# A change to a kernel

A Trainium2 kernel in raw Bass. Each change is traced through the code before it is run; then its result is given, and at the end why.

## The inputs

The reference program's inputs, by name, type and shape:

~~~text
L0_attn_x: float32 [16, 512, 128]
L0_attn_qkv_w: float32 [384, 128]
L0_attn_qkv_b: float32 [384]
L0_attn_proj_w: float32 [128, 128]
L0_attn_proj_b: float32 [128]
L0_ffn_router_w: float32 [160, 128]
L0_ffn_expert_bias: float32 [160]
L0_ffn_w_gate: float32 [160, 64, 128]
L0_ffn_w_down: float32 [160, 128, 64]
L0_ffn_w_gate_shared: float32 [64, 128]
L0_ffn_w_down_shared: float32 [128, 64]
L0_c: float32 [16, 128]
L0_wmod: float32 [128, 768]
~~~

## The kernel

This version passes the check below. Parts that the changes do not touch are left out, as marked.

~~~python
from contextlib import ExitStack
import concourse.bass as bass
import concourse.mybir as mybir
from concourse.alu_op_type import AluOpType as ALU
F32, BF16, I32, U32 = mybir.dt.float32, mybir.dt.bfloat16, mybir.dt.int32, mybir.dt.uint32
ACT = mybir.ActivationFunctionType
AX = mybir.AxisListType
P = 128
NB, S, D = 16, 512, 128
NT = S // P
H, HD = 16, 8
NE, TOPK, INTER = 160, 8, 64
NPAGE = NE + NB * S * TOPK // P
# ... lines 14 to 29 left out
class Events:
    def __init__(self, sem, names):
        self.sem, self.names, self.k = sem, names, 0
    def done(self, ins, name):
        assert self.names[self.k % len(self.names)] == name, (name, self.names[self.k % len(self.names)])
        self.k += 1
        ins.then_inc(self.sem, 1)
    def wait(self, eng, name, n):
        wait(eng, self.sem, n * len(self.names) + self.names.index(name) + 1)
def wait(eng, sem, value):
    if not isinstance(value, int) or value > 0:
        eng.wait_ge(sem, value)
    if not isinstance(value, int) and eng.engine == mybir.EngineType.SP:
        apart(eng)
def apart(eng):
    eng.nop(nofuse=True)
def merge(*streams):
    timed = []
    for order, (steps, start, end, *lag) in enumerate(streams):
        share = (end - start) / len(steps)
        for k, step in enumerate(steps):
            for j, (name, f) in enumerate(step.items()):
                at = start + share * (k + 0.5 + j * (lag[0] if lag else 0.9) / max(len(step) - 1, 1))
                timed.append((at, order, k, j, {name: f}))
# ... lines 54 to 58 left out
def build(nc, x, wts, bvec, brow, wexp, wds, const, constb, out):
    with ExitStack() as ctx:
        def sb(name, shape, dt=F32):
            return ctx.enter_context(nc.sbuf_tensor(name, shape, dt))
        def sem(name):
            return ctx.enter_context(nc.semaphore(name))
# ... lines 65 to 70 left out
        nw = wts.shape[1]
        w_all = sb("w_all", [P, nw])
        col = {}
        at = 0
        for name, width in (("wq", D), ("wqr", D), ("wk", D), ("wkr", D), ("wv", D), ("wp", D), ("rw", NE),
                            ("wmod", 6 * D), ("cT", NB), ("wgs", INTER), ("bq", 1), ("bqr", 1), ("bk", 1),
                            ("bkr", 1), ("bp", 1)):
            col[name] = w_all[:, at:at + width]
            at += width
        assert at == nw
# ... lines 81 to 112 left out
        stat = sb("stat", [P, NT, 6])
        mv = sb("mv", [P, NT, 2])
        var = sb("var", [P, NT])
        rstd = sb("rstd", [P, NT])
        xn = sb("xn", [P, NT, D])
        hT = sb("hT", [P, S])
        rot_a = sb("rot_a", [P, S])
        rot_b = sb("rot_b", [P, S])
        full = sb("full", [P, S])
        rest = sb("rest", [P, S])
        part = {"q": sb("q_part", [P, 3, S], BF16), "k": sb("k_part", [P, 3, S], BF16)}
        rmax = sb("rmax", [P, 2, 8, NT])
        rmax_rest = sb("rmax_rest", [P, 64])
        rmax_part = sb("rmax_part", [P, 3, 64], BF16)
        rmax_T = sb("rmax_T", [64, 3 * P], BF16)
        oT = sb("oT", [P, 2, S])
        rden = sb("rden", [P, NT, 4])
        onorm = sb("onorm", [P, NT, D])
        on_att = sb("on_att", [P, 2, S])
        onT, att = on_att[:, 0, :], on_att[:, 1, :]
        stat2 = sb("stat2", [P, NT, 6])
        mv2 = sb("mv2", [P, NT, 2])
        var2 = sb("var2", [P, NT])
        rstd2 = sb("rstd2", [P, NT])
        xn2 = sb("xn2", [P, NT, D])
        h2T = sb("h2T", [P, S])
        h2 = sb("h2", [P, NT, D])
        logit = sb("logit", [P, NT, NE])
        free_rows = sb("free_rows", [P, GRP, D])
# ... lines 142 to 147 stand in the diff
        pos_s = sb("pos_s", [P, NT * TOPK], U32)
        pos_all = sb("pos_all", [P, NB, NT * TOPK], U32)
        wts_all = sb("wts_all", [P, NB, NT * TOPK])
        step_p = sb("step_p", [P, 2, NE])
        place = xn2[:, :, :].rearrange("p t d -> p (t d)")[:, 0:2 * NE].rearrange("p (t k) -> p t k", k=NE)
        junk = on_att[:, :, :].rearrange("p a t -> p (a t)").bitcast(BF16)[:, 0:TOPK * NE] \
            .rearrange("p (k e) -> p k e", k=TOPK)
        page_bc = sb("page_bc", [P, 2, NE])
        rows = sb("rows", [1, 2, NE])
        filled = sb("filled", [1, NE], BF16)
        fill = sb("fill", [1, NE])
        total = sb("total", [1, NE])
        total_i = sb("total_i", [1, NE], I32)
        full_i = sb("full_i", [1, NE], I32)
        newp = sb("newp", [1, NE])
        endp = sb("endp", [1, NE])
        cur = sb("cur", [1, NE])
        curd = sb("curd", [1, NE])
        nextp = sb("nextp", [1, 1])
        bank = [ctx.enter_context(nc.psum_tensor(f"bank{i}", [P, 512], F32)) for i in range(8)]
        MX, ST, PV, MA, MB = bank[0:2], bank[2:5], bank[5], bank[6], bank[7]
        s_const, s_x, s_zero, s_set, s_zfill, s_rest = (
            sem(n) for n in ("s_const", "s_x", "s_zero", "s_set", "s_zfill", "s_rest"))
        s_modd, s_modp, s_moda = sem("s_modd"), sem("s_modp"), sem("s_moda")
        pre_d = Events(sem("pre_d"), ["stats", "aggr", "var", "xn", "q_a", "q_b", "q", "k_a", "k_b", "k", "v"])
        pre_g = Events(sem("pre_g"), ["rstd", "q_rest", "q_3", "k_rest", "k_3"])
        pre_a = Events(sem("pre_a"), ["hT", "q_1", "q_2", "k_1", "k_2"])
        pre_p = Events(sem("pre_p"), ["T", "q_a", "q_b", "k_a", "k_b", "v"])
        s_store = {"q": sem("s_store_q"), "k": sem("s_store_k")}
        s_mxp, s_mxd = sem("s_mxp"), sem("s_mxd")
        fin_d = Events(sem("fin_d"), ["m1", "rest", "m2", "m3"])
        s_finp, s_fina, s_mstore = sem("s_finp"), sem("s_fina"), sem("s_mstore")
        s_ldm = [sem(f"s_ldm{c}") for c in range(4)]
        s_lde = [sem(f"s_lde{c}") for c in range(4)]
        s_exp, s_exa = sem("s_exp"), sem("s_exa")
# ... lines 183 to 194 stand in the diff
        SETDONE = 9
        def plain_rows(e, n):
            for d, src in ((qd, zerob), (kd, oneb)):
                e.dma_start(d[bass.ds(n, 1), :, MAXROW:64].rearrange("o a r (g t) -> (r g) (o a) t", t=S),
                            src[:, :].rearrange("p (o t) -> p o t", o=1).broadcast_to([P, 2, S])).then_inc(s_rest, 16)
        setup = [
            {"sp": lambda e: [
                e.dma_start(xr[:, 0:NT, :], x[0].rearrange("(t p) d -> p t d", p=P)).then_inc(s_x, 16),
                e.dma_start(w_all[:, :], wts).then_inc(s_const, 16),
                e.dma_start(c_all[:, :], const).then_inc(s_const, 16),
                e.dma_start(cb_all[:, :], constb).then_inc(s_const, 16),
                e.dma_start(bv_bc[:, :], bvec.partition_broadcast(P)).then_inc(s_const, 16),
                e.dma_start(eb_row[:, :], brow).then_inc(s_const, 16),
                e.dma_start(wds_sb[:, :], wds).then_inc(s_const, 16),
                e.wait_ge(s_set, 2),
                plain_rows(e, 0),
                e.wait_ge(s_x, 16),
                e.dma_start(xr[:, NT:2 * NT, :], x[1].rearrange("(t p) d -> p t d", p=P)).then_inc(s_x, 16)]},
            {"pool": lambda e: [
                e.memset(v_ext[:, :, :, :], 0.0).then_inc(s_zero, 1),
                e.wait_ge(s_zero, 1),
                e.memset(v_ext[:, :, :, HD:HD + 1], 1.0).then_inc(s_zero, 1)],
             "dve": lambda e: [
                e.memset(zerob[:, :], 0.0).then_inc(s_set, 1),
                e.memset(oneb[:, :], 1.0).then_inc(s_set, 1),
                e.memset(mhalf[:, :], -0.5).then_inc(s_set, 1),
                e.memset(ones_row[:, :], 1.0).then_inc(s_set, 1),
                e.memset(zero_row[:, :], 0.0).then_inc(s_set, 1),
                e.memset(fill[:, :], 0.0).then_inc(s_set, 1),
# ... lines 224 to 229 left out
            {"dve": lambda e: [e.wait_ge(s_moda, 1),
                               e.tensor_scalar(sig_c[:, :], sig_c[:, :], 1.0, None, ALU.add).then_inc(s_modd, 1),
# ... lines 232 to 234 left out
                               e.tensor_tensor(silu_c[:, :], sig_c[:, :], col["cT"], ALU.mult).then_inc(s_modd, 1)]},
# ... lines 236 to 238 left out
            {"dve": lambda e: [
# ... lines 240 to 242 left out
                e.tensor_scalar(gsign[:, :, :], mod[:, 2::3, :], 0.0, 2.0, ALU.is_ge, ALU.mult).then_inc(s_modd, 1),
                e.tensor_scalar(gneg[:, :, :], mod[:, 2::3, :], -1.0, 0.25, ALU.mult, ALU.max).then_inc(s_modd, 1),
# ... lines 245 to 247 left out
                e.scalar_tensor_tensor(out=mod[:, 2::3, :], in0=gsign[:, :, :], scalar=-1.0, in1=gabs[:, :, :],
                                       op0=ALU.add, op1=ALU.mult).then_inc(s_modd, 1),
                e.tensor_scalar(mod[:, 1::3, :], mod[:, 1::3, :], 1.0, None, ALU.add).then_inc(s_modd, 1),
                e.wait_ge(s_modd, 9),
                e.tensor_scalar(ga_bp[:, :], mod[:, 2, :], col["bp"], None, ALU.mult).then_inc(s_modd, 1)]},
        ]
        MODDONE = 10
        def xtile(n, t):
            return xr[:, bass.ds(n * NT + t, 1), :].rearrange("p o d -> p (o d)")
        def seq(n):
            return xr[:, bass.ds(n * NT, NT), :]
        def mcol(j, n):
            return mod[:, j, bass.ds(n, 1)]
# ... lines 261 to 265 left out
        Z0 = (NE // GRP + S * TOPK // P // GRP) // ZG
        ZN = S * TOPK // P // GRP // ZG
        def clear(e, z):
            dst = pages[bass.ds(z * (ZG * GRP * P), ZG * GRP * P), :].rearrange("(b p r) c -> p b (r c)", b=ZG, p=P)
            src = free_rows[:, :, :].rearrange("p (o r) c -> p o (r c)", o=1).broadcast_to([P, ZG, GRP * D])
# ... lines 271 to 275 left out
        def pre(n):
            steps = []
            def ln(e):
# ... lines 279 to 281 left out
                apart(e)
                for t in range(NT):
                    last = e.bn_stats(stat[:, t, :], xtile(n, t))
                pre_d.done(last, "stats")
                pre_d.wait(e, "stats", n)
                apart(e)
                for t in range(NT):
                    last = e.bn_aggr(mv[:, t, :], stat[:, t, :])
                pre_d.done(last, "aggr")
                pre_d.wait(e, "aggr", n)
                pre_d.done(e.tensor_scalar(var[:, :], mv[:, :, 1], EPS, None, ALU.add), "var")
            def rs(e):
                pre_d.wait(e, "var", n)
                if isinstance(n, int) and n == 0:
                    e.wait_ge(s_set, 3)
                pre_g.done(e.tensor_tensor(rstd[:, :], var[:, :], mhalf[:, :], ALU.pow), "rstd")
            steps.append({"dve": ln, "pool": rs})
            def norm(e):
                pre_g.wait(e, "rstd", n)
                pre_p.wait(e, "T", n - 1)
                for t in range(NT):
                    last = e.tensor_scalar(xn[:, t, :], xtile(n, t), mv[:, t, 0:1], rstd[:, t:t + 1],
                                           ALU.subtract, ALU.mult)
                pre_d.done(last, "xn")
            def tr(e):
                pre_d.wait(e, "xn", n)
# ... lines 308 to 310 left out
                for t in range(NT):
                    last = e.transpose(MA[:, t * P:(t + 1) * P], xn[:, t, :], ident)
# ... lines 313 to 318 left out
            for w, prev in (("q", None), ("k", "q")):
# ... lines 320 to 325 left out
                def rope_a(e, w=w):
# ... lines 327 to 329 left out
                    pre_d.done(e.scalar_tensor_tensor(out=rot_a[:, :], in0=MA[:, :], scalar=col["b" + w], in1=cosT,
                                                      op0=ALU.add, op1=ALU.mult), w + "_a")
# ... lines 332 to 334 left out
                def rope_b(e, w=w):
                    pre_p.wait(e, w + "_b", n)
                    pre_d.done(e.scalar_tensor_tensor(out=rot_b[:, :], in0=MA[:, :], scalar=col["b" + w + "r"],
                                                      in1=sinT, op0=ALU.add, op1=ALU.mult), w + "_b")
                def turned(e, w=w):
                    pre_d.wait(e, w + "_b", n)
                    pre_g.wait(e, "k_rest" if w == "q" else "q_rest", n - 1 if w == "q" else n)
                    pre_d.done(e.tensor_tensor(full[:, :], rot_a[:, :], rot_b[:, :], ALU.add), w)
# ... lines 343 to 358 left out
                def store(e, w=w):
                    pre_g.wait(e, w + "_3", n)
                    stacks = (qd if w == "q" else kd)[bass.ds(n, 1)].rearrange("o a r (g t) -> (o a) r g t", t=S)
                    for first, parts in (Q_RUNS if w == "q" else K_RUNS):
                        m = len(parts)
                        for par in range(2):
                            dst = stacks[par, first * 8:(first + m) * 8].rearrange("(s r) g t -> (r g) s t", s=m)
                            src = part[w][par * 64:(par + 1) * 64, parts[0]:parts[0] + (1 if w == "q" else m), :]
                            e.dma_start(dst, src.broadcast_to([64, m, S]) if w == "q" and m > 1 else src) \
# ... lines 368 to 379 left out
            def v_keep(e):
                pre_p.wait(e, "v", n)
                pre_d.done(e.tensor_tensor(
                    vh[:, bass.ds(n, 1), :].rearrange("p o (t d) -> p (o t) d", d=D),
                    MA[:, :].rearrange("p (t d) -> p t d", d=D),
                    bv_bc[:, :].rearrange("p (o d) -> p o d", o=1).broadcast_to([P, NT, D]), ALU.add), "v")
# ... lines 386 to 405 left out
        def max_unit(n, g):
# ... lines 407 to 423 left out
            def reduce(e):
# ... lines 425 to 427 left out
                apart(e)
                for h, i, c0 in pieces:
                    last = e.tensor_tensor_reduce(
                        out=masked[:, g % 2, c0:c0 + (i + 1) * P], in0=MX[g % 2][:, c0:c0 + (i + 1) * P],
                        in1=mask_w[:, S - (i + 1) * P:S], scale=1.0, scalar=NEG, op0=ALU.add, op1=ALU.max,
# ... lines 433 to 435 left out
        def max_end(n):
            def split(e):
                flat = rmax[:, :, :, :].rearrange("p a h i -> p (a h i)")
                e.wait_ge(s_mxd, (n + 1) * 4 * UNITS)
                wait(e, s_finp, n)
                fin_d.done(e.tensor_scalar(rmax_part[:, 0, :], flat, -1.0, None, ALU.mult), "m1")
                fin_d.wait(e, "m1", n)
                fin_d.done(e.scalar_tensor_tensor(out=rmax_rest[:, :], in0=flat, scalar=-1.0,
                                                  in1=rmax_part[:, 0, :], op0=ALU.mult, op1=ALU.subtract), "rest")
# ... lines 445 to 450 left out
            def turn(e):
                fin_d.wait(e, "m3", n)
                apart(e)
# ... lines 454 to 456 left out
            def keep(e):
# ... lines 458 to 460 left out
            def store(e):
                wait(e, s_fina, n + 1)
                for par in range(2):
                    dst = qd[bass.ds(n, 1), par].rearrange("o r t -> (o r) t")[MAXROW:MAXROW + 3, :]
# ... lines 465 to 467 left out
            return {"dve": split, "pe": turn, "act": keep, "sp": store}
        def stack(d, n, c):
            return d[bass.ds(n, 1)].rearrange("o a r t -> (o a r) t")[:, 2 * c * S:(2 * c + 2) * S]
# ... lines 471 to 481 left out
        def exp_unit(n, g):
# ... lines 483 to 495 left out
            def hide(e, pick, at, width):
# ... lines 497 to 500 left out
                over = late[rows_, at:at + width]
                if m == 2:
                    over = over.rearrange("p (m q) -> p m q", m=1).broadcast_to([P // 2, 2, width])
# ... lines 504 to 528 left out
        def attend(n):
            def pv(c):
                def vx(e):
# ... lines 532 to 535 left out
                    e.activation(v_ext[:, :, 4 * c:4 * c + 4, 0:HD],
                                 vh[:, bass.ds(n, 1), :].rearrange("p o (t h d) -> p (o t) h d", t=NT, d=HD)
# ... lines 538 to 559 left out
                def norm(e):
# ... lines 561 to 567 left out
                    e.tensor_tensor(onorm[:, :, 32 * c:32 * c + 32].rearrange("p t (g d) -> p t g d", g=4),
                                    heads[:, :, :, 0:HD],
                                    rden[:, :, :].rearrange("p t (g o) -> p t g o", o=1)
                                    .broadcast_to([P, NT, 4, HD]), ALU.mult).then_inc(s_on, 1)
# ... lines 572 to 591 left out
                        todo.extend(pv(c))
            while todo_m or todo_e:
                gm, ge = [], []
                if todo_m and (not both or len(todo_m) > 4 * UNITS - LEAD):
                    gm, todo_m = todo_m[:2], todo_m[2:]
                elif todo_m:
                    gm, todo_m, ge, todo_e = todo_m[:1], todo_m[1:], todo_e[:1], todo_e[1:]
                else:
                    ge, todo_e = todo_e[:2], todo_e[2:]
                units_m, units_e = [max_unit(nm, g) for g in gm], [exp_unit(ne, g) for g in ge]
                step = {"pe": pair(*units_m, *units_e)}
                if units_m:
                    step["dve"] = lambda e, us=units_m: [u[3](e) for u in us]
                if units_e:
                    step["act"] = lambda e, us=units_e: [u[3](e) for u in us]
                steps.append(step)
                m_loads(gm)
                e_after(ge)
                if gm and not todo_m:
                    steps.append(max_end(nm))
                    steps.extend(exp_loads(nm, (0,)))
            return steps + todo + (exp_loads(nm, (1,)) if nm is not None else [])
        def scatter(e, n, t, k):
            if t == 0 and k == 0:
                post_d.wait(e, "pos_s", n)
                post_a.wait(e, "h2", n)
                wait(e, s_zfill, 16 * (Z0 + ZN * n))
                apart(e)
            e.indirect_dma_start(
# ... lines 621 to 626 stand in the diff
            def on_turn(e):
                e.wait_ge(s_on, 4 * (n + 1))
                A_.wait(e, "h2", n - 1)
                for t in range(NT):
                    last = e.transpose(MB[:, t * P:(t + 1) * P], onorm[:, t, :], ident)
# ... lines 632 to 638 stand in the diff
                A_.wait(e, "onT", n)
                P_.done(e.matmul(MB[:, :], col["wp"], onT, start=True, stop=True), "proj")
            def gate(e):
                P_.wait(e, "proj", n)
                A_.done(e.activation(att, MB[:, :], ACT.Identity, bias=ga_bp[:, bass.ds(n, 1)],
                                     scale=mcol(2, n)), "att")
            steps.append({"pe": proj, "act": gate})
            def att_turn(e):
                A_.wait(e, "att", n)
                for t in range(NT):
                    last = e.transpose(MB[:, t * P:(t + 1) * P], att[:, t * P:(t + 1) * P], ident)
                P_.done(last, "attT")
            def residual(e):
                P_.wait(e, "attT", n)
                D_.done(e.tensor_tensor(seq(n), seq(n), MB[:, :].rearrange("p (t d) -> p t d", d=D), ALU.add), "x1")
            def measure(e):
                D_.wait(e, "x1", n)
                apart(e)
                for t in range(NT):
                    last = e.bn_stats(stat2[:, t, :], xtile(n, t))
                D_.done(last, "stats")
                D_.wait(e, "stats", n)
                apart(e)
                for t in range(NT):
                    last = e.bn_aggr(mv2[:, t, :], stat2[:, t, :])
                D_.done(last, "aggr")
                D_.wait(e, "aggr", n)
                D_.done(e.tensor_scalar(var2[:, :], mv2[:, :, 1], EPS, None, ALU.add), "var")
            def rs(e):
                D_.wait(e, "var", n)
                G_.done(e.tensor_tensor(rstd2[:, :], var2[:, :], mhalf[:, :], ALU.pow), "rstd")
            steps += [{"pe": att_turn, "dve": residual}, {"dve": measure, "pool": rs}]
            def norm(e):
                G_.wait(e, "rstd", n)
                for t in range(NT):
                    last = e.tensor_scalar(xn2[:, t, :], xtile(n, t), mv2[:, t, 0:1], rstd2[:, t:t + 1],
                                           ALU.subtract, ALU.mult)
                D_.done(last, "xn")
            def turn(e):
                D_.wait(e, "xn", n)
                for t in range(NT):
                    last = e.transpose(MB[:, t * P:(t + 1) * P], xn2[:, t, :], ident)
                P_.done(last, "h2T")
            def modulate(e):
                P_.wait(e, "h2T", n)
                A_.done(e.activation(h2T[:, :], MB[:, :], ACT.Identity, bias=mcol(3, n), scale=mcol(4, n)), "h2T")
                wait(e, s_vx, 4 * (n + 1))
                A_.done(e.activation(vh[:, bass.ds(n, 1), :].rearrange("p o t -> p (o t)"), MB[:, :],
                                     ACT.Identity, bias=mcol(3, n), scale=mcol(4, n)), "h2T_keep")
            steps.append({"dve": norm, "pe": turn, "act": modulate})
            for half in range(2):
                def route(e, half=half):
                    A_.wait(e, "h2T_keep" if half == 0 else "log0", n)
                    for k in range(2):
                        t = 2 * half + k
                        e.matmul(MB[:, k * NE:(k + 1) * NE], ones_row[:, :], eb_row[:, :], start=True, stop=False)
                        last = e.matmul(MB[:, k * NE:(k + 1) * NE], h2T[:, t * P:(t + 1) * P], col["rw"],
                                        start=False, stop=True)
                    P_.done(last, f"log{half}")
                def route_keep(e, half=half):
                    P_.wait(e, f"log{half}", n)
                    if half == 0:
                        D_.wait(e, "cut", n - 1)
                    A_.done(e.activation(logit[:, 2 * half:2 * half + 2, :],
                                         MB[:, 0:2 * NE].rearrange("p (t k) -> p t k", k=NE), ACT.Identity),
                            f"log{half}")
                steps.append({"pe": route, "act": route_keep})
            def top(e):
                A_.wait(e, "log1", n)
                apart(e)
# ... lines 709 to 717 stand in the diff
            def choose(e):
                D_.wait(e, "cut", n)
                P_.wait(e, "z1", n - 1)
                D_.done(e.tensor_scalar(chosen[:, :, :], logit_cut[:, :, :], NEG, None, ALU.is_equal), "chosen")
            def count(e):
                D_.wait(e, "chosen", n)
# ... lines 724 to 733 stand in the diff
                D_.done(e.tensor_scalar(sg[:, :, :], sg[:, :, :], 1.0, None, ALU.add), "w1")
                D_.wait(e, "w1", n)
                D_.done(e.reciprocal(sg[:, :, :], sg[:, :, :]), "w2")
                D_.wait(e, "w2", n)
                D_.done(e.tensor_reduce(sg_sum[:, :], sg[:, :, :], AX.X, ALU.add), "w3")
                D_.wait(e, "w3", n)
                D_.done(e.tensor_scalar(sg_sum[:, :], sg_sum[:, :], 1e-9, None, ALU.add), "w4")
                D_.wait(e, "w4", n)
                D_.done(e.reciprocal(sg_sum[:, :], sg_sum[:, :]), "w5")
            steps.append({"act": sig, "dve": weigh})
            paging = (
                ("total", lambda e: e.tensor_tensor(total[:, :], fill[:, :], MB[0:1, 0:NE], ALU.add)),
                ("total_i", lambda e: e.tensor_scalar(total_i[:, :], total[:, :], float(P - 1), None, ALU.add)),
                ("full_i", lambda e: e.tensor_scalar(full_i[:, :], total_i[:, :], 7, None, ALU.logical_shift_right)),
                ("newp", lambda e: e.tensor_scalar(newp[:, :], full_i[:, :], -1.0, 0.0, ALU.add, ALU.max)),
                ("endp", lambda e: e.tensor_tensor_scan(endp[:, :], newp[:, :], zero_row[:, :], nextp[:, :],
                                                        ALU.add, ALU.add)),
                ("curd0", lambda e: e.tensor_tensor(curd[:, :], endp[:, :], newp[:, :], ALU.subtract)),
                ("jump0", lambda e: e.tensor_tensor(rows[:, 0, :], curd[:, :], cur[:, :], ALU.subtract)),
                ("jump", lambda e: e.tensor_scalar(rows[:, 0, :], rows[:, 0, :], float(P), -float(P), ALU.mult, ALU.add)),
                ("openrow", lambda e: e.tensor_scalar(rows[:, 1, :], cur[:, :], float(P), float(P), ALU.mult, ALU.add)),
                ("filled", lambda e: e.tensor_scalar(filled[:, :], fill[:, :], -float(P), None, ALU.add)),
                ("fill", lambda e: e.scalar_tensor_tensor(out=fill[:, :], in0=newp[:, :], scalar=-float(P),
                                                          in1=total[:, :], op0=ALU.mult, op1=ALU.add)),
                ("curd1", lambda e: e.scalar_tensor_tensor(out=curd[:, :], in0=endp[:, :], scalar=-1.0, in1=cur[:, :],
                                                           op0=ALU.add, op1=ALU.subtract)),
                ("curd2", lambda e: e.scalar_tensor_tensor(out=curd[:, :], in0=newp[:, :], scalar=0.0, in1=curd[:, :],
                                                           op0=ALU.is_gt, op1=ALU.mult)),
                ("cur", lambda e: e.tensor_tensor(cur[:, :], cur[:, :], curd[:, :], ALU.add)),
# ... lines 763 to 777 left out
                                 start=True, stop=True), "bc")
            def spread_keep(e):
                P_.wait(e, "bc", n)
                D_.wait(e, "place1", n - 1)
                A_.done(e.activation(page_bc[:, :, :].rearrange("p a k -> p (a k)"), MB[:, 0:2 * NE],
                                     ACT.Identity), "bc")
            def ends_store(e):
                D_.wait(e, "endp", n)
                e.dma_start(ends_d[:, bass.ds(n * NE, NE)], endp[:, :]).then_inc(s_ends, 16)
            for k in range(0, len(paging), 3):
                steps.append({"dve": lambda e, k=k: [page_op(e, kk) for kk in range(k, min(k + 3, len(paging)))]})
            steps.append({"pe": spread, "act": spread_keep, "sp": ends_store})
            for half in range(2):
                def rank(e, half=half):
                    if half == 0:
                        A_.wait(e, "bc", n)
                    else:
                        D_.wait(e, "zs0", n)
                    for k in range(2):
                        dst = MB[:, k * NE:(k + 1) * NE]
                        e.matmul(dst, onesb[0:1, :], filled[:, :], start=True, stop=False)
                        for t in range(2 * half + k):
                            e.matmul(dst, onesb, chosen[:, t, :], start=False, stop=False)
                        last = e.matmul(dst, upper, chosen[:, 2 * half + k, :], start=False, stop=True)
                    P_.done(last, f"z{half}")
                def where(e, half=half):
                    z = MB[:, 0:2 * NE].rearrange("p (t k) -> p t k", k=NE)
                    wide = [page_bc[:, a:a + 1, :].broadcast_to([P, 2, NE]) for a in range(2)]
                    P_.wait(e, f"z{half}", n)
                    A_.wait(e, "bc", n)
# ... lines 808 to 814 stand in the diff
                def pick(e, half=half):
                    D_.wait(e, f"place{half}", n)
                    apart(e)
                    for k in range(2):
# ... lines 819 to 825 stand in the diff
                    last = e.transpose(MB[:, t * P:(t + 1) * P], h2T[:, t * P:(t + 1) * P], ident)
                P_.done(last, "h2")
            def back_keep(e):
                P_.wait(e, "h2", n)
                wait(e, s_scat, 16 * NT * TOPK * n)
                A_.done(e.activation(h2[:, :, :], MB[:, :].rearrange("p (t d) -> p t d", d=D), ACT.Identity), "h2")
            steps.append({"pe": back, "act": back_keep})
            def keep(e):
                D_.wait(e, "pos1", n)
                wait(e, s_scat, 16 * NT * TOPK * n)
# ... lines 836 to 846 stand in the diff
        def turn_a(i, ex_=True, pre_=True, mx_=True, post_=True, scat_=True):
            streams = []
            if ex_ or mx_:
                streams.append((core(i if ex_ else None, i + 1 if mx_ else None), 0.0, 0.97, 0.95))
            if ex_:
                streams.append((exp_loads(i, (2,)), 0.27, 0.27))
                streams.append((exp_loads(i, (3,)), 0.52, 0.52))
            if isinstance(i, int) and i <= 0:
                streams.append((first_clears()[(0, 1, 5)[i + 2]:(1, 5, Z0)[i + 2]], 0.2, 0.9))
                if i > -2:
                    streams.append((x_loads(2, 4) if i == -1 else x_loads(4, 9) + x_loads(9, NB), 0.1, 0.6))
            else:
                streams.append((clears(i), 0.3, 0.7))
            if pre_ and not (isinstance(i, int) and i == -2):
                streams.append(([{"sp": lambda e: plain_rows(e, i + 2)}], 0.05, 0.05))
            if pre_:
                streams.append((pre(i + 2), 0.0, 0.85))
                streams.append((max_loads(i + 2, (0, 1)), 0.93, 0.96))
            if post_:
                streams.append((post(i - 1), 0.0, 0.97))
            if scat_:
                streams.append((scatters(i - 2), 0.0, 0.8))
            return merge(*streams)
        small = sb("small", [P, 4, PCOL])
        tab = qm[0:1, :, :, :].rearrange("p a h t -> p (a h t)").bitcast(I32)[:, 0:PCOL * P]
        table_i = sb("table_i", [P, PCOL], I32)
        arena = prob[:, :, :].rearrange("p a b -> p (a b)")
        ends_bc = arena[:, 0:NB * NE]
        ends_junk = arena[:, NB * NE:4 * NB * NE].bitcast(BF16).rearrange("p (c e) -> p c e", c=PCOL)
        w_in = arena[:, 0:4 * GRP * WROW].rearrange("p (g j w) -> p g j w", g=4, j=GRP)
# ... lines 877 to 883 left out
        y8 = vh[:, :, :].rearrange("p n t -> p (n t)").rearrange("p (i k d) -> p i k d", i=TILES, k=TOPK)
        o_sb = oT[:, :, :].rearrange("p a t -> p (a t)").rearrange("p (i d) -> p i d", d=D)
        s_wl = [sem(f"s_wl{g}") for g in range(4)]
        s_xl = [sem(f"s_xl{g}") for g in range(4)]
        s_ys = [sem(f"s_ys{g}") for g in range(4)]
        s_T, s_XT, s_G, s_H, s_Y, s_YD, s_YA = (sem(n) for n in ("s_T", "s_XT", "s_G", "s_H", "s_Y", "s_YD", "s_YA"))
        LAST = NB - 1
        table = [
# ... lines 892 to 895 left out
            {"dve": lambda e: [
                e.wait_ge(s_tab, 16),
                post_d.wait(e, "wts", LAST),
                [e.tensor_scalar(ends_junk[:, c, :], ends_bc, page_no[:, c:c + 1], 0.0, ALU.is_le, ALU.add,
                                 accum_out=small[:, 0, c:c + 1]) for c in range(PCOL)],
                [e.tensor_scalar(junk[:, c, 0:NB], ends_bc.rearrange("p (n k) -> p n k", k=NE)[:, :, NE - 1],
                                 page_no[:, c:c + 1], 0.0, ALU.is_le, ALU.add,
                                 accum_out=small[:, 1, c:c + 1]) for c in range(PCOL)][-1].then_inc(s_tabd, 1),
                e.wait_ge(s_tabd, 1),
                e.scalar_tensor_tensor(out=small[:, 2, :], in0=small[:, 1, :], scalar=-float(NE), in1=small[:, 0, :],
                                       op0=ALU.mult, op1=ALU.add).then_inc(s_tabd, 1),
# ... lines 907 to 910 left out
                e.tensor_tensor(small[:, 0, :], small[:, 0, :], small[:, 3, :], ALU.mult).then_inc(s_tabd, 1),
                e.wait_ge(s_tabd, 5),
                e.tensor_tensor(small[:, 0, :], small[:, 0, :], small[:, 2, :], ALU.add).then_inc(s_tabd, 1),
                e.wait_ge(s_tabd, 6),
                e.tensor_scalar(table_i[:, :], small[:, 0, :], float(P), float((NE - 1) * P), ALU.mult, ALU.min)
# ... lines 916 to 924 left out
        s_gbd, s_gbp, s_gba = (sem(n) for n in ("s_gbd", "s_gbp", "s_gba"))
        s_shu, s_sha, s_shd, s_shg, s_shx = (sem(n) for n in ("s_shu", "s_sha", "s_shd", "s_shg", "s_shx"))
        ones_sq = xn[:, 0, :]
        diag4 = xn2[:, :, :]
        def gate_step(q):
            def dg(e):
                if q == 0:
                    pre_p.wait(e, "v", LAST)
# ... lines 933 to 935 left out
                for a in range(4):
                    last = e.tensor_scalar(diag4[:, a, :], ident, mod[:, 5, 4 * q + a:4 * q + a + 1], None, ALU.mult)
                last.then_inc(s_gbd, 1)
            def mm(e):
                if q == 0:
                    post_a.wait(e, "h2", LAST)
# ... lines 942 to 956 left out
        def shared():
            steps = []
            for n in range(NB):
# ... lines 960 to 976 left out
                def add(e, n=n, b=b):
# ... lines 978 to 981 left out
                    e.tensor_tensor(sh_tmp[b].rearrange("p (t d) -> p t d", d=D),
                                    bank[2 * b + 1][:, :].rearrange("p (t d) -> p t d", d=D),
                                    gb_bc[:, n:n + 1, :].broadcast_to([P, NT, D]), ALU.mult).then_inc(s_shg, 1)
                    e.wait_ge(s_shg, n + 1)
                    e.tensor_tensor(seq(n), seq(n), sh_tmp[b].rearrange("p (t d) -> p t d", d=D), ALU.add) \
                     .then_inc(s_shx, 1)
                steps.append({"pe": up, "act": act})
                steps.append({"pe": down, "dve": add})
            return [steps[0]] + [st for n in range(1, NB) for st in (steps[2 * n], steps[2 * n - 1])] + [steps[-1]]
        TX, GT, YP = bank[0:2], bank[2:4], [bank[4:6], bank[6:8]]
        def b_rows(d, G):
            return d[bass.ds(G * GRP * P, GRP * P), :].rearrange("(j p) d -> p j d", p=P)
        def b_load(e, k):
            _, wrow = nc.values_load_multi_w_load_instructions(
                tab[0:1, bass.ds(k * 4 * GRP, 4 * GRP)], engines=[mybir.EngineType.SP],
                min_val=0, max_val=(NE - 1) * P,
                skip_runtime_bounds_check_because="every entry is a count, at least 0, and cut at the last expert")
            def weights(g):
                for j in range(GRP):
                    e.dma_start(w_in[:, g, j, :], wexp[bass.ds(wrow[g * GRP + j], P), :]).then_inc(s_wl[g], 16)
            def rows_in(g):
                e.dma_start(x_in[:, g, :, :], b_rows(pages, 4 * k + g)).then_inc(s_xl[g], 16)
            if isinstance(k, int) and k == 0:
                for g in range(4):
                    weights(g)
                e.wait_ge(s_scat, 16 * NT * TOPK * NB)
# ... lines 1008 to 1015 left out
        def y_store(e, k, g):
# ... lines 1017 to 1019 left out
            apart(e)
            e.dma_start(b_rows(results, G), y_sb[:, g, :, :]).then_inc(s_ys[g], 16)
        def b_steps(k, which):
            steps = []
            for g in which:
# ... lines 1025 to 1036 left out
                def gate(e, G=G - 1, g=(g - 1) % 4, loads=k + 1 if g >= 1 else k):
# ... lines 1038 to 1040 left out
                    for j in range(GRP):
                        half = 64 * (j % 2)
                        last = e.matmul(GT[g % 2][half:half + 64, (j // 2) * P:(j // 2 + 1) * P],
# ... lines 1044 to 1050 left out
                def down(e, G=G - 2, g=(g - 2) % 4):
# ... lines 1052 to 1054 left out
                    for j in range(GRP):
                        half = 64 * (j % 2)
                        last = e.matmul(YP[g % 2][j % 2][:, (j // 2) * D:(j // 2 + 1) * D],
                                        h_g[g % 2][half:half + 64, (j // 2) * P:(j // 2 + 1) * P],
                                        w_in[half:half + 64, g, j, INTER:WROW], start=True, stop=True)
# ... lines 1060 to 1086 left out
        s_gt = [sem(f"s_gt{i}") for i in range(TILES)]
        s_o = [sem(f"s_o{i}") for i in range(TILES)]
        sum_d = Events(sem("sum_d"), ["mul", "sum", "gate", "fin"])
        def gathers(e, n):
# ... lines 1091 to 1093 left out
            for t in range(NT):
                i, T = (n * NT + t) % TILES, n * NT + t
                sum_d.wait(e, "sum", T - TILES)
                for k in range(TOPK):
                    e.indirect_dma_start(
                        out=y8[:, i, k, :], out_offset=None, in_=results[0:ready * 4 * GRP * P, :],
                        in_offset=bass.IndirectOffsetOnAxis(ap=pos_all[:, n, t * TOPK + k:t * TOPK + k + 1], axis=0),
                    ).then_inc(s_gt[i], 16)
        def combine(e, m, i):
            n, t, T = 2 * m + i // 4, i % 4, TILES * m + i
            weights = wts_all[:, bass.ds(n, 1), t * TOPK:(t + 1) * TOPK].rearrange("p o (k c) -> p (o k) c", c=1)
            e.wait_ge(s_gt[i], 16 * TOPK * (m + 1))
            sum_d.done(e.tensor_tensor(y8[:, i, :, :], y8[:, i, :, :], weights.broadcast_to([P, TOPK, D]), ALU.mult), "mul")
            sum_d.wait(e, "mul", T)
            wait(e, s_o[i], 16 * m)
            sum_d.done(e.tensor_reduce(o_sb[:, i, :], y8[:, i, :, :].rearrange("p k d -> p d k"), AX.X, ALU.add), "sum")
            sum_d.wait(e, "sum", T)
            sum_d.done(e.tensor_tensor(o_sb[:, i, :], o_sb[:, i, :],
                                       gb_bc[:, bass.ds(n, 1), :].rearrange("p o d -> p (o d)"), ALU.mult), "gate")
            sum_d.wait(e, "gate", T)
            sum_d.done(e.tensor_tensor(o_sb[:, i, :], o_sb[:, i, :], xtile(n, t), ALU.add), "fin")
        def put(e, m, i):
            sum_d.wait(e, "fin", TILES * m + i)
            e.dma_start(out[bass.ds(2 * m + i // 4, 1), (i % 4) * P:(i % 4 + 1) * P, :].rearrange("o p d -> p (o d)"),
                        o_sb[:, i, :]).then_inc(s_o[i], 16)
        def body(e, name, m):
            ks = [LONE + BPT * m + q for q in range(BPT)]
            if name == "sp":
                for q, k in enumerate(ks):
                    if not isinstance(m, int):
                        if q == 0:
                            put(e, m - 1, q)
                        put(e, m - 1, q + 1)
                    b_load(e, k)
            if name in ("pe", "act", "dve"):
                steps = [st for k in ks for st in b_steps(k, range(4))]
                for at, step in enumerate(steps):
                    run(name, e, [step])
                    if name == "dve" and at % 7 in (3, 6):
                        combine(e, m, 2 * (at // 7) + (at % 7 == 6))
        def experts(e, name):
            if name == "sp":
                for k in range(2):
# ... lines 1137 to 1142 stand in the diff
                with e.Fori(2, LONE) as k:
                    run(name, e, b_steps(k, range(4)))
            if name == "pool":
                e.wait_ge(s_shd, NB)
                for n in range(NB):
                    gathers(e, n)
            else:
                body(e, name, 0)
                with e.Fori(1, BODIES) as m:
                    body(e, name, m)
            if name == "sp":
                for g in range(4):
                    y_store(e, NGRP // 4 - 1, g)
                for i in range(TILES):
                    put(e, BODIES - 1, i)
                with e.Fori(BODIES, NB // 2) as m:
                    for i in range(TILES):
                        put(e, m, i)
                for i in range(TILES):
                    e.wait_ge(s_o[i], 16 * NB // 2)
            if name in ("pe", "dve", "act"):
                run(name, e, b_steps(NGRP // 4, range(2)))
            if name == "dve":
                with e.Fori(BODIES, NB // 2) as m:
                    for i in range(TILES):
                        combine(e, m, i)
        def program(name):
            def f(e):
                run(name, e, setup)
# ... lines 1172 to 1192 left out
def kernel(L0_attn_x, L0_attn_qkv_w, L0_attn_qkv_b, L0_attn_proj_w, L0_attn_proj_b, L0_ffn_router_w,
# ... lines 1194 to 1206 left out
    wts = np.concatenate([
# ... lines 1208 to 1225 left out
    arrays = {"x": a(L0_attn_x), "wts": wts, "bvec": bv, "brow": a(L0_ffn_expert_bias)[None, :],
# ... lines 1227 to 1234 left out
~~~

## The check

Each version is built for the chip and then run in the instruction-level simulator with its race detector on. The run must end, and the outputs must be finite and agree with the reference within bounds. A version can fail by a data race, a semaphore race, a deadlock, NaN or inf, wrong values, a read of memory that it has not written, or a refusal by the build. The simulator fills memory that was never written with NaN and refuses most reads of bytes that still belong to an earlier tile.

## Change 1, to the kernel above

~~~diff
--- before.py
+++ after.py
@@ -142,6 +142,9 @@
         logit_cut = on_att[:, :, :].rearrange("p a t -> p (a t)")[:, 0:NT * NE].rearrange("p (t k) -> p t k", k=NE)
         chosen = sb("chosen", [P, NT, NE], BF16)
         v8 = sb("v8", [P, NT, TOPK])
+        i8 = sb("i8", [P, NT, TOPK], U32)
+        j8 = sb("j8", [P, NT, TOPK], U32)
+        hit = sb("hit", [P, NT, TOPK, TOPK])
         pos8 = sb("pos8", [P, NT, TOPK])
         sg = sb("sg", [P, NT, TOPK])
         sg_sum = sb("sg_sum", [P, NT])
@@ -183,12 +186,12 @@
         s_pv, s_ov, s_ot, s_rd, s_on, s_vx = (sem(n) for n in ("s_pv", "s_ov", "s_ot", "s_rd", "s_on", "s_vx"))
         post_p = Events(sem("post_p"), ["onT", "proj", "attT", "h2T", "log0", "log1", "cnt", "bc", "z0", "z1", "h2"])
         post_a = Events(sem("post_a"), ["onT", "att", "h2T", "h2T_keep", "log0", "log1", "sig", "bc", "h2"])
-        post_d = Events(sem("post_d"), ["x1", "stats", "aggr", "var", "xn", "v8", "cut", "chosen",
+        post_d = Events(sem("post_d"), ["x1", "stats", "aggr", "var", "xn", "v8", "i8", "cut", "chosen",
                                         "w1", "w2", "w3", "w4", "w5", "total", "total_i", "full_i", "newp", "endp",
                                         "curd0", "jump0", "jump", "openrow", "filled", "fill", "curd1", "curd2", "cur", "nextp",
-                                        "step0", "zs0", "place0", "pos0", "step1", "zs1", "place1", "pos1",
-                                        "pos_s", "pos_all", "wts"])
-        post_g = Events(sem("post_g"), ["rstd"])
+                                        "step0", "zs0", "place0", "pos0", "at0", "step1", "zs1", "place1", "pos1", "at1",
+                                        "pos_s", "pos_all", "wts", "same"])
+        post_g = Events(sem("post_g"), ["rstd", "hit", "four", "two", "wts"])
         s_scat = sem("s_scat")
         s_ends = sem("s_ends")
         s_tab, s_tabd, s_tabp = sem("s_tab"), sem("s_tabd"), sem("s_tabp")
@@ -621,6 +624,10 @@
                 out=pages, in_=h2[:, t, :], in_offset=None,
                 out_offset=bass.IndirectOffsetOnAxis(ap=pos_s[:, t * TOPK + k:t * TOPK + k + 1], axis=0),
             ).then_inc(s_scat, 16)
+        def over_rank(a):
+            return a[:, :, :].rearrange("p t (k o) -> p t k o", o=1).broadcast_to([P, NT, TOPK, TOPK])
+        def over_place(a):
+            return a[:, :, :].rearrange("p t (o k) -> p t o k", o=1).broadcast_to([P, NT, TOPK, TOPK])
         def post(n):
             steps = []
             P_, A_, D_, G_ = post_p, post_a, post_d, post_g
@@ -632,7 +639,7 @@
                 P_.done(last, "onT")
             def on_keep(e):
                 P_.wait(e, "onT", n)
-                D_.wait(e, "pos1", n - 1)
+                D_.wait(e, "at1", n - 1)
                 A_.done(e.activation(onT, MB[:, :], ACT.Identity), "onT")
             steps.append({"pe": on_turn, "act": on_keep})
             def proj(e):
@@ -709,9 +716,13 @@
                 for t in range(NT):
                     last = e.max(v8[:, t, :], logit[:, t, :])
                 D_.done(last, "v8")
-            def cut(e):
+            def top_at(e):
                 D_.wait(e, "v8", n)
                 apart(e)
+                for t in range(NT):
+                    last = e.max_index(i8[:, t, :], v8[:, t, :], logit[:, t, :])
+                D_.done(last, "i8")
+            def cut(e):
                 for t in range(NT):
                     last = e.match_replace(logit_cut[:, t, :], v8[:, t, :], logit[:, t, :], NEG)
                 D_.done(last, "cut")
@@ -724,10 +735,10 @@
                 for t in range(NT):
                     last = e.matmul(MB[0:1, 0:NE], onesb[:, 0:1], chosen[:, t, :], start=(t == 0), stop=(t == NT - 1))
                 P_.done(last, "cnt")
-            steps += [{"dve": top}, {"dve": cut}, {"dve": choose, "pe": count}]
+            steps += [{"dve": top}, {"dve": top_at}, {"dve": cut}, {"dve": choose, "pe": count}]
             def sig(e):
                 D_.wait(e, "v8", n)
-                D_.wait(e, "wts", n - 1)
+                G_.wait(e, "hit", n - 1)
                 A_.done(e.activation(sg[:, :, :], v8[:, :, :], ACT.Exp, scale=-1.0), "sig")
             def weigh(e):
                 A_.wait(e, "sig", n)
@@ -808,7 +819,7 @@
                     D_.done(e.scalar_tensor_tensor(out=step_p[:, :, :], in0=z, scalar=TAKEN, in1=wide[0],
                                                    op0=ALU.is_ge, op1=ALU.mult), f"step{half}")
                     if half == 1:
-                        D_.wait(e, "pos0", n)
+                        D_.wait(e, "at0", n)
                     D_.done(e.tensor_tensor(place[:, :, :], z, wide[1], ALU.add), f"zs{half}")
                     D_.wait(e, f"zs{half}", n)
                     D_.done(e.tensor_tensor(place[:, :, :], place[:, :, :], step_p[:, :, :], ALU.add), f"place{half}")
@@ -819,7 +830,14 @@
                         last = e.max(pos8[:, 2 * half + k, :], place[:, k, :])
                     D_.done(last, f"pos{half}")
                 steps.append({"pe": rank, "dve": where})
+                def pick_at(e, half=half):
+                    D_.wait(e, f"pos{half}", n)
+                    apart(e)
+                    for k in range(2):
+                        last = e.max_index(j8[:, 2 * half + k, :], pos8[:, 2 * half + k, :], place[:, k, :])
+                    D_.done(last, f"at{half}")
                 steps.append({"dve": pick})
+                steps.append({"dve": pick_at})
             def back(e):
                 D_.wait(e, "zs1", n)
                 for t in range(NT):
@@ -836,11 +854,25 @@
                 D_.done(e.tensor_scalar(pos_s[:, :], pos8[:, :, :].rearrange("p t k -> p (t k)"), -TAKEN, None, ALU.add), "pos_s")
                 D_.done(e.tensor_scalar(pos_all[:, bass.ds(n, 1), :].rearrange("p o k -> p (o k)"),
                                         pos8[:, :, :].rearrange("p t k -> p (t k)"), -TAKEN, None, ALU.add), "pos_all")
-                D_.done(e.scalar_tensor_tensor(
-                    out=wts_all[:, bass.ds(n, 1), :].rearrange("p o (t k) -> p (o t) k", k=TOPK), in0=sg[:, :, :], scalar=2.5,
+                D_.done(e.scalar_tensor_tensor(out=sg[:, :, :], in0=sg[:, :, :], scalar=2.5,
                     in1=sg_sum[:, :].rearrange("p (t o) -> p t o", o=1).broadcast_to([P, NT, TOPK]),
                     op0=ALU.mult, op1=ALU.mult), "wts")
-            steps.append({"dve": keep})
+                G_.wait(e, "hit", n - 1)
+                G_.wait(e, "wts", n - 1)
+                D_.wait(e, "at1", n)
+                D_.done(e.tensor_tensor(hit[:, :, :, :], over_rank(j8), over_place(i8), ALU.is_equal), "same")
+            def same(e):
+                D_.wait(e, "same", n)
+                G_.done(e.tensor_tensor(hit[:, :, :, :], hit[:, :, :, :], over_place(sg), ALU.mult), "hit")
+                G_.wait(e, "hit", n)
+                flat = hit[:, :, :, :].rearrange("p t k r -> p (t k) r")
+                G_.done(e.tensor_tensor(flat[:, :, 0:4], flat[:, :, 0:4], flat[:, :, 4:8], ALU.add), "four")
+                G_.wait(e, "four", n)
+                G_.done(e.tensor_tensor(flat[:, :, 0:2], flat[:, :, 0:2], flat[:, :, 2:4], ALU.add), "two")
+                G_.wait(e, "two", n)
+                G_.done(e.tensor_tensor(wts_all[:, bass.ds(n, 1), :].rearrange("p o (k c) -> p (o k) c", c=1),
+                                        flat[:, :, 0:1], flat[:, :, 1:2], ALU.add), "wts")
+            steps.append({"dve": keep, "pool": same})
             return steps
         def scatters(n):
             return [{"pool": lambda e, t=t, k=k: scatter(e, n, t, k)} for t in range(NT) for k in range(TOPK)]
@@ -1137,6 +1169,8 @@
                     b_load(e, k)
                 with e.Fori(2, LONE) as k:
                     b_load(e, k)
+            if name == "dve":
+                post_g.wait(e, "wts", LAST)
             if name in ("pe", "dve", "act"):
                 for k in range(2):
                     run(name, e, b_steps(k, range(4)))
~~~

### Trace

1. The hunks in order.
- Allocation: adds `i8`, `j8` (U32, [P,4,8]) and `hit` (F32, [P,4,8,8]). That is 128 + 128 + 1024 = 1280 bytes per partition.
- Events: `post_d` gains "i8", "at0", "at1", "same". `post_g` grows from one name to five.
- Two view helpers, `over_rank` and `over_place`.
- `on_keep` waits for "at1" of n-1 instead of "pos1".
- `top_at` is new; `cut` loses its wait and `apart`.
- `sig` waits on the Pool's "hit" of n-1 instead of DVE "wts".
- `where` at half 1 waits for "at0" instead of "pos0".
- `pick_at` is added after each `pick`.
- `keep` scales `sg` in place and forms `hit`; the new Pool function `same` writes `wts_all`.
- `experts` gains a DVE wait on `post_g` "wts" of LAST.

2. Does the code order match the name lists? `Events.done` asserts this at build. In `merge`, a lone item of step k sits at k+0.5 and the second item of a two-item step at k+1.4. `top`, `top_at`, `cut`, `choose` therefore lie one step apart, giving "v8", "i8", "cut", "chosen". `where` of half 0 is second in its step (k+1.4), `pick` is at k+1.5, `pick_at` at k+2.5, and the next `where` at k+4.4. This gives step0, zs0, place0, pos0, at0, step1, zs1, place1, pos1, at1. `keep` then gives pos_s, pos_all, wts, same. `rs` gives "rstd"; `same` gives hit, four, two, wts. Both lists agree with the code.

3. Semaphore values for `post_g` (5 names). At n=0, "hit" of -1 is -5+1+1=-3 and "wts" of -1 is -5+4+1=0; both are skipped by `value > 0`. At n=1 they are 2 and 5: sequence 0's second and fifth Pool increments. At n=8, 37 and 40. At LAST=15 the DVE wait is 75+5=80, the total of 16 passes of 5. Only the Pool increments this semaphore, and the existing `G_.wait(e, "rstd", n)` becomes 5n+1, which follows the list length.
The waits for "hit", "four" and "two" each order the next dependent add, so the Pool's read-after-write chain is closed by waits rather than by queue order.

4. `cut` without its wait. It reads `v8` and `logit`. `top_at` runs earlier on the same DVE queue and has `D_.wait(e, "v8", n)`, so the maxima have completed before `cut` is reached. `top_at` writes `i8`, which `cut` does not touch. The removed `apart` followed a wait; `cut` now starts without one of its own. The preceding DVE step, from whichever printed stream, ends in an instruction. The next reader of `logit_cut`, `choose`, waits for "cut". `logit` is overwritten only after `D_.wait(e, "cut", n - 1)` in `route_keep`, and "cut" comes after "i8", so the index read is covered as well.

5. `i8` and `j8` across sequences. Could `top_at` of n+1 overwrite `i8` while "same" of n still reads it? `top_at` waits for "v8" of n+1, a count beyond "same" of n on the same semaphore, whose increments come from one in-order engine. `j8` is rewritten by `pick_at` after "pos0" of n+1, also beyond "same" of n. The first writes precede the first read: "same" waits for "at1" of n, which lies after "i8", "at0" and every column of both (t=0..3; rows 0,1 then 2,3). No uninitialised element is read.

6. `place` lies in `xn2`. `pick_at` of half 0 reads it; `where` of half 1 writes it at "zs1", behind `D_.wait(e, "at0", n)`. `pick_at` of half 1 reads it last. The next writer is `norm` of n+1, which waits for `post_g` "rstd" of n+1, itself after "var" of n+1, beyond "at1" of n in the DVE count. `on_keep` writes `onT`, part of `on_att`, only after "at1" of n-1. Later, `diag4` is written by DVE behind hidden lines 933 to 935; the printed `table` step has DVE wait for `post_d` "wts" of LAST, after "at1". Where that step stands relative to the gates is left out.

7. `sg` now has three engines. ACT writes it in `sig`, DVE rewrites it in `weigh` and in "wts", and the Pool reads it at "hit". Pool read after DVE write: `same` waits for "same" of n, which comes after "wts". ACT overwrite of n+1: `G_.wait(e, "hit", n - 1)` is placed after the read. DVE writes at n+1 follow `A_.wait(e, "sig", n)`, so they inherit that order. `keep` reads `sg_sum` of "w5"; it first waits for "pos1" of n, far beyond "w5". The in-place product has the same pattern on both sides, so no shifted overlap.

8. `hit`. DVE writes it at "same" after `G_.wait(e, "wts", n - 1)`, the last Pool reader. `four` writes columns 0:4 and reads 0:4 and 4:8; `two` writes 0:2 from 0:2 and 2:4; the last adds column 0 and column 1. Shapes: `flat` is [P,32,8], and the output rearranges [P,1,32] to [P,32,1], equal to both inputs. Each Pool operand stays in its own partitions, and all are SBUF, so the Trainium skill's "GPSIMD Engine Reference" ban on PSUM is not touched.

9. Operand forms. `over_rank(j8)` collapses to 32 by 8 with step 0; `over_place(i8)` has three free dims [4 step 8, 8 step 0, 8 step 1]. The passing `onorm` multiply is also written with three free dims and a broadcast. The comparison inputs are both U32 of at most 159, exact under the fp32 computing that "VectorE: DVE Perf Modes" describes. `max_index` writes U32 into [P,8] from 8 values and 160 elements, one row at a time.

10. Are the values right? `hit[t,k,r]` is 1 where the expert in place order k equals the expert in score order r; multiplied by `sg[t,r]` and summed over r, it gives the weight for the row gathered from `pos_all[t,k]`. Eight chosen experts appear once in each list, so exactly one r matches. Exact score ties are the doubtful case, improbable with float logits. The sums add zeros, so they are exact. Before this, weights in score order met positions in place order, so the change improves pairing.

11. Deadlock? In turn i, the Pool queue holds `scatters(i-2)` up to 0.8 and `same` of i-1 at the end. `same` waits on `keep`, which waits for scatters already issued ahead of it and for `post_g` of i-2, from the previous turn. `sig` needs "hit" of i-2, also previous. Nothing points forward.

12. The consumer. `combine` on DVE reads `wts_all`, now written by the Pool. The wait for 80 stands in `experts` before the DVE runs `b_steps` or any `combine`. All `combine` calls come later on that queue. The printed wait for `post_d` "wts" in `table` protects `junk`, which the Pool does not use.

13. Space: 1280 bytes per partition; the total cannot be formed from the printed lines, so a refusal remains a small doubt.

14. Weighing. No step ended in a fault. The riskiest new access is the DVE read of `wts_all` in `combine`, closed by `post_g.wait(e, "wts", LAST)`; next is ACT's overwrite of `sg`, closed by the "hit" wait. Residual doubts are the SBUF total and hidden lines. The forecast is a pass.

Verdict before the run: it passes the check (chance of passing: 85 in 100).

### Result

The version passed the check. It also gave the right result on a Trainium2 chip.

## Why change 1 passed

A near version failed with a data race:

~~~text
RaceCondition: Single-core race (core 0)
READ(j8) without proper synchronization with prior op WRITE(j8) which is DVE instruction #569, but this READ is only synchronized with DVE instructions through #567.
Prior Instruction I-11052 : DVE MaxIndex out=[dt.uint32@j8_set+16:[[32, 128], [1, 8]]] in=[dt.float32@pos8_set+16:[[32, 128], [1, 8]], dt.float32@xn2_set:[[512, 128], [1, 160]]] 
Current Instruction I-11058 : DVE TensorTensor out=[dt.float32@hit_set:[[256, 128], [1, 256]]] in=[dt.uint32@j8_set:[[32, 128], [1, 32], [0, 8]], dt.uint32@i8_set:[[32, 128], [8, 4], [0, 8], [1, 8]]] op=AluOpType.is_equal  update:S[post_d]++1
~~~

From that version to this one:

~~~diff
--- before.py
+++ after.py
@@ -860,4 +860,5 @@
                 G_.wait(e, "hit", n - 1)
                 G_.wait(e, "wts", n - 1)
+                D_.wait(e, "at1", n)
                 D_.done(e.tensor_tensor(hit[:, :, :, :], over_rank(j8), over_place(i8), ALU.is_equal), "same")
             def same(e):
~~~

The new compare on DVE, `e.tensor_tensor(hit[:, :, :, :], over_rank(j8), over_place(i8), ALU.is_equal)`, reads what DVE itself wrote in `pick_at`. That is where it breaks most easily.

The rule comes from two places. The message asks for a synchronisation that covers the writing instruction. The Trainium skill's "VectorE: DVE Perf Modes" says that the drain does not make a same-engine read-after-write safe.

`where` of half 1 waits for "at0", which covers rows 0 and 1 of `j8`. Of DVE's own events, `keep` otherwise waits only for "pos1", which precedes the `pick_at` of half 1. `D_.wait(e, "at1", n)` covers rows 2 and 3.

The near version lacks only that line. Its message names the pair: the MaxIndex I-11052 writes `j8_set+16`, which is row 2 (2 × 8 = 16), and the compare I-11058 reads all of `j8`. The writer is DVE #569, but the synchronisation reaches only #567. `i8` draws no complaint in that message: its "i8" count lies before "pos1".

On a chip the near version is not run. The three DVE operations of `keep` stand between the pair, and the skill measured that one intervening DVE operation removes staleness in its cases, so harm there is unsettled. The version with the wait was right on the chip.

The trace in hindsight. Step 5 decided it: it asks whether every row of `j8` is covered and closes on the "at1" wait, the very line that the near version lacks. The `post_g` values of step 3 (-3, 0, 2, 5, 37, 40, 80), the 1280 bytes of step 13 and the merge positions of step 2 recount correctly. Step 14 ranks `wts_all` as riskiest, while the near version's failure lay at `j8`; that is a ranking only. Step 6 rests partly on left-out lines about `diag4`, and step 13 could not total the space. The result settles the space doubt and, for the test's inputs, the tie doubt of step 10.

To carry over. When a step is inserted after an event that a later same-engine reader waits on, check that the reader waits for the inserted step's own event or a later one of that engine, directly or through another engine's event that itself comes after a wait for it, or that an explicit drain stands between; queue order on DVE and the older event do not cover the new writes.
